# Issue order of the first adaLN modulation product and the first LayerNorm mean on the tensor engine

A Trainium2 kernel in raw Bass, reviewed for correctness before it was run.

## The reference

~~~python
import numpy as np
import jax
import jax.numpy as jnp
def _softmax(x, axis=-1):
    return jax.nn.softmax(x, axis=axis)
def _gelu(x):
    return jax.nn.gelu(x, approximate=True)
def _silu(x):
    return jax.nn.silu(x)
def _sigmoid(x):
    return jax.nn.sigmoid(x)
def _layernorm(x, axis=-1, eps=1e-05):
    m = jnp.mean(x, axis=axis, keepdims=True)
    v = jnp.var(x, axis=axis, keepdims=True)
    return (x - m) / jnp.sqrt(v + eps)
def _scatter_add(tgt, idx, src, axis=0):
    return tgt.at[idx].add(src)
def _segment_sum(src, seg, n):
    return jax.ops.segment_sum(src, seg, n)
kernel_name = 'mk_cond_resid_d2_seqx_r8_1a7272'
def setup_inputs(seed: int=0):
    np.random.seed(seed)
    _w = jnp.asarray
    def _rec_inputs():
        import jax
        import jax.numpy as jnp
        _rk = jax.random.key(seed)
        x = -0.000125 + 0.9999 * jax.random.normal(jax.random.fold_in(_rk, 1), (32, 32, 256), jnp.float32)
        _lenS = 32 - jax.random.randint(jax.random.fold_in(_rk, 7), (32,), 0, max(1, 32 // 4) + 1, jnp.int32)
        _lenS2 = 32 - jax.random.randint(jax.random.fold_in(_rk, 8), (32,), 0, max(1, 32 // 4) + 1, jnp.int32)
        cond_2048 = 0.000782532 + 0.100527 * jax.random.normal(jax.random.fold_in(_rk, 11), (32, 256), jnp.float32)
        return (x, cond_2048)
    x, cond_2048 = _rec_inputs()
    def _L0_cond_setup():
        import jax, jax.numpy as jnp
        import numpy as np
        key = jax.random.key(seed)
        k1, k2 = jax.random.split(key)
        B, T, C, K = (4, 512, 256, 4)
        x = jax.random.normal(k1, (B, T, C), dtype=jnp.float32)
        w = jax.random.normal(k2, (K, 1, C), dtype=jnp.float32) * 0.1
        return {'x': x, 'w': w}
    _L0_cond_all = _L0_cond_setup()
    _L0_cond_in = {k: v for k, v in _L0_cond_all.items() if k in ()}
    del _L0_cond_all
    def _L1_cond_setup():
        import jax, jax.numpy as jnp
        import numpy as np
        DIM = 256
        H = 16
        DH = 128
        INNER = H * DH
        MLP = 4 * DIM
        B, T = (2, 256)
        EPS = 1e-06
        def _ln(x):
            mu = jnp.mean(x, axis=-1, keepdims=True)
            var = jnp.var(x, axis=-1, keepdims=True)
            return (x - mu) * jax.lax.rsqrt(var + EPS)
        key = jax.random.key(seed)
        ks = jax.random.split(key, 12)
        s = 0.02
        return {'x': jax.random.normal(ks[0], (B, T, DIM), jnp.float32), 'timestep_embed': jax.random.normal(ks[1], (B, DIM), jnp.float32), 'ada_w': jax.random.normal(ks[2], (DIM, 6 * DIM), jnp.float32) * s, 'ada_b': jnp.zeros((6 * DIM,), jnp.float32), 'qkv_w': jax.random.normal(ks[3], (DIM, 3 * INNER), jnp.float32) * s, 'qkv_b': jnp.zeros((3 * INNER,), jnp.float32), 'out_w': jax.random.normal(ks[4], (INNER, DIM), jnp.float32) * s, 'out_b': jnp.zeros((DIM,), jnp.float32), 'ffn_w1': jax.random.normal(ks[5], (DIM, MLP), jnp.float32) * s, 'ffn_b1': jnp.zeros((MLP,), jnp.float32), 'ffn_w2': jax.random.normal(ks[6], (MLP, DIM), jnp.float32) * s, 'ffn_b2': jnp.zeros((DIM,), jnp.float32)}
    _L1_cond_all = _L1_cond_setup()
    _L1_cond_in = {k: v for k, v in _L1_cond_all.items() if k in ('ada_w', 'ada_b', 'qkv_w', 'qkv_b', 'out_w', 'out_b', 'ffn_w1', 'ffn_b1', 'ffn_w2', 'ffn_b2')}
    del _L1_cond_all
    return {'x': x, 'cond_2048': cond_2048, 'L1_cond_ada_w': _L1_cond_in['ada_w'], 'L1_cond_ada_b': _L1_cond_in['ada_b'], 'L1_cond_qkv_w': _L1_cond_in['qkv_w'], 'L1_cond_qkv_b': _L1_cond_in['qkv_b'], 'L1_cond_out_w': _L1_cond_in['out_w'], 'L1_cond_out_b': _L1_cond_in['out_b'], 'L1_cond_ffn_w1': _L1_cond_in['ffn_w1'], 'L1_cond_ffn_b1': _L1_cond_in['ffn_b1'], 'L1_cond_ffn_w2': _L1_cond_in['ffn_w2'], 'L1_cond_ffn_b2': _L1_cond_in['ffn_b2']}
def reference(x, cond_2048, L1_cond_ada_w, L1_cond_ada_b, L1_cond_qkv_w, L1_cond_qkv_b, L1_cond_out_w, L1_cond_out_b, L1_cond_ffn_w1, L1_cond_ffn_b1, L1_cond_ffn_w2, L1_cond_ffn_b2):
    import jax
    import jax.numpy as jnp
    def _L0_cond_ref(x, w):
        import jax, jax.numpy as jnp
        import numpy as np
        K = w.shape[0]
        C = x.shape[-1]
        y = jax.lax.conv_general_dilated(x, w, window_strides=(1,), padding=[(K - 1, 0)], dimension_numbers=('NHC', 'HIO', 'NHC'), feature_group_count=C)
        return y
    def _L1_cond_ref(x, timestep_embed, ada_w, ada_b, qkv_w, qkv_b, out_w, out_b, ffn_w1, ffn_b1, ffn_w2, ffn_b2):
        import jax, jax.numpy as jnp
        import numpy as np
        DIM = 256
        H = 16
        DH = 128
        INNER = H * DH
        MLP = 4 * DIM
        B, T = (2, 256)
        EPS = 1e-06
        def _ln(x):
            mu = jnp.mean(x, axis=-1, keepdims=True)
            var = jnp.var(x, axis=-1, keepdims=True)
            return (x - mu) * jax.lax.rsqrt(var + EPS)
        Bc, Tc, D = x.shape
        ada = (timestep_embed @ ada_w + ada_b)[:, None, :]
        shift1, scale1, gate1, shift2, scale2, gate2 = jnp.split(ada, 6, axis=-1)
        x1 = _ln(x) * (1.0 + scale1) + shift1
        qkv = (x1 @ qkv_w + qkv_b).reshape(Bc, Tc, 3, H, DH)
        q, k, v = (qkv[:, :, 0], qkv[:, :, 1], qkv[:, :, 2])
        scale = DH ** (-0.5)
        attn = jnp.einsum('bthd,bshd->bhts', q, k) * scale
        attn = jax.nn.softmax(attn, axis=-1)
        attn_out = jnp.einsum('bhts,bshd->bthd', attn, v).reshape(Bc, Tc, INNER)
        attn_out = attn_out @ out_w + out_b
        x = x + gate1 * attn_out
        x2 = _ln(x) * (1.0 + scale2) + shift2
        h = jax.nn.gelu(x2 @ ffn_w1 + ffn_b1, approximate=False)
        x = x + gate2 * (h @ ffn_w2 + ffn_b2)
        return x
    x = x + _L0_cond_ref(x, cond_2048[:, None, :])
    x = x + _L1_cond_ref(x, cond_2048, L1_cond_ada_w, L1_cond_ada_b, L1_cond_qkv_w, L1_cond_qkv_b, L1_cond_out_w, L1_cond_out_b, L1_cond_ffn_w1, L1_cond_ffn_b1, L1_cond_ffn_w2, L1_cond_ffn_b2)
    return x
_drawn_inputs = setup_inputs
def setup_inputs(seed=0):
    import zlib
    import numpy as np
    out = dict(_drawn_inputs(seed))
    spreads = {'L1_cond_ada_b': (0.0, 0.8),
     'L1_cond_qkv_b': (0.0, 0.8),
     'L1_cond_out_b': (0.0, 2.0),
     'L1_cond_ffn_b1': (0.0, 0.8),
     'L1_cond_ffn_b2': (0.0, 2.0)}
    factors = {'L1_cond_ada_w': 8.0,
     'L1_cond_qkv_w': 8.0,
     'L1_cond_out_w': 8.0,
     'L1_cond_ffn_w1': 8.0,
     'L1_cond_ffn_w2': 8.0}
    for name, (base, spread) in spreads.items():
        noise = np.random.default_rng([zlib.crc32(name.encode()), seed]).standard_normal(out[name].shape)
        drawn = base * np.exp(spread * noise) if base else spread * noise
        out[name] = jnp.asarray(drawn.astype(out[name].dtype))
    for name, factor in factors.items():
        out[name] = (out[name] * factor).astype(out[name].dtype)
    return out
~~~

## The kernel before

This version passed the check below.

Parts that the change does not touch are left out, as marked.

~~~python
from contextlib import ExitStack
import concourse.bass as bass
from concourse import mybir
F32 = mybir.dt.float32
F32R = mybir.dt.float32r
ALU = mybir.AluOpType
ACT = mybir.ActivationFunctionType
AX_X = mybir.AxisListType.X
P = 128
HALVES = 2
EPS = 1e-6
def cond_resid_block_kernel(nc, x, cond, ada_w, ada_b, qkv_w, qkv_b, out_w, out_b,
                            ffn_w1, ffn_b1, ffn_w2, ffn_b2, out):
    B, T, C = x.shape
    TOK = B * T
    CT = C // P
    INNER = out_w.shape[0]
    NH = INNER // P
    GH = 4
    NG = NH // GH
    HT = TOK // HALVES
    HB = B // HALVES
    TG = HT // P
    QB = P // T
    MLP = ffn_w1.shape[1]
    MT = MLP // P
    ADA = ada_w.shape[1] // P
    SCALE = float(P) ** -0.5
    PIECE = 512
    UNIT_BANKS = 2 * GH + TG
    assert T == 32 and HT == PIECE and GH * P == PIECE and CT == 2 and MT == 8
    B_QKV, B_ADA = 0, 3 * NH
    B_OUT = B_ADA + ADA
    B_F1 = B_OUT + CT
    B_F2 = B_F1 + MT
    NBIAS = B_F2 + CT
    SHIFT1, SCALE1, GATE1, SHIFT2, SCALE2, GATE2 = range(6)
    ADA1 = 2 * CT
    PE_LAGS = [[0] + list(range(6, 17)), [0] + list(range(3, 18)), [0] + list(range(8, 16))]
    DVE_LAGS = [[j for j in range(1, T) if j not in lags] for lags in PE_LAGS]
    DIAG_LAGS = PE_LAGS[0] + sorted(set(PE_LAGS[1] + PE_LAGS[2]) - set(PE_LAGS[0]))
    ND = len(DIAG_LAGS) * CT
    DVE_STEPS = [sum(CT * (len(d) + 1) for d in DVE_LAGS[:n]) for n in range(4)]
    CHUNKS = [(0, HT // 2), (HT // 2, HT // 2), (HT, HT)]
    NC = len(CHUNKS)
    NORMS = CHUNKS + [(0, HT), (HT, HT)]
    with ExitStack() as ctx:
        def sb(name, shape, dt=F32):
            return ctx.enter_context(nc.sbuf_tensor(name, shape, dt))
        def sem(name):
            return ctx.enter_context(nc.semaphore(name))
# ... lines 52 to 81 left out
        with nc.sbuf_tensor("diag", [P, ND, P], F32) as diag, \
                nc.sbuf_tensor("adaw", [P, CT, ada_w.shape[1]], F32) as adaw:
# ... lines 84 to 93 left out
        banks = [ctx.enter_context(nc.psum_tensor(f"bank{i}", [P, 512], F32)) for i in range(8)]
        PB, S_BANK, OB, YB = banks[0:3], banks[3], banks[4:6], banks[6:8]
# ... lines 96 to 106 left out
        s_cpe, s_cdve = sem("conv_pe_done"), sem("conv_dve_steps")
        s_adap, s_adat = sem("ada_product"), sem("ada_steps")
        s_in, s_mean, s_xm, s_sq = sem("ln_input"), sem("ln_mean"), sem("ln_centred"), sem("ln_squares")
        s_var, s_ve, s_rs, s_rb = sem("ln_var"), sem("ln_var_eps"), sem("ln_rstd"), sem("ln_rstd_spread")
# ... lines 111 to 134 left out
        def ln_in(n, ct):
            return part(xc if n < NC else yacc, ct, NORMS[n])
        def ln_c(n, ct):
            return part(yacc if n < NC else x0, ct, NORMS[n])
        def ln_sq(n, ct):
            if n < NC:
                return part(x0, ct, NORMS[n])
            return half(x0, ct, 1) if n == NC else sq2[:, ct, :]
        CONV_BANKS = [PB[0:2], YB, YB]
        STAT_BANK = [S_BANK, S_BANK, S_BANK, YB[0], OB[0]]
        RSTD_BANK = [S_BANK, S_BANK, S_BANK, S_BANK, OB[0]]
        ADA_PARTS = [(0, ADA1), (ADA1, 2 * ADA1), (2 * ADA1, ADA)]
        ADA_BANKS = [PB[2], PB[0], PB[1]]
        ADA_STEPS = [1, 3, 4]
        ALL, FRONT, BACK = slice(0, HT), slice(0, HT // 2), slice(HT // 2, HT)
# ... lines 150 to 156 left out
        def _(sp):
# ... lines 158 to 187 left out
            for i in range(4):
                sp.wait_ge(s_wlo, 8 * (NG - 1) + 2 * i + 2)
                dst = raw[:, 1024 * i:1024 * (i + 1)]
                if i < 2:
                    sp.dma_start(dst, w1_v[:, i, :]).then_inc(s_raw[i], 16)
                else:
                    sp.dma_start(dst.rearrange("p (k n) -> p k n", k=4), w2_v[:, 4 * (i - 2):4 * (i - 1), :])\
                        .then_inc(s_raw[i], 16)
# ... lines 196 to 250 left out
        def _(a):
            a.dma_start(crow[:, :], cond).then_inc(s_row[0], 16)
            def high_parts(hg, pieces):
                first = isinstance(hg, int) and hg == 0
                for p in pieces:
                    cols = slice(PIECE * p, PIECE * (p + 1))
                    if p % 2 == 0:
                        a.wait_ge(s_raw[p // 2], hg * 16 + 16)
                        if not first:
                            if p < 6:
                                a.wait_ge(s_proj, hg * 24 - 8 + 4 * (p // 2))
                            else:
                                a.wait_ge(s_y, hg * 4)
                    a.activation(wh[:, cols], raw[:, cols], ACT.Copy).then_inc(s_whi, 1)
# ... lines 265 to 279 left out
            def group_biases(hg, first, count):
                if not (isinstance(hg, int) and hg == 0):
                    if first == 0:
                        a.wait_ge(s_ev, hg * 24)
                    else:
                        a.wait_ge(s_ohi, hg * 8)
                    a.sem_inc(s_bgfree, 1)
# ... lines 287 to 308 left out
            def evac(hg, u, j):
                a.wait_ge(s_proj, hg * 24 + (12 * u + j + 1))
                src = PB[j % 3][:, :]
                if j < 2 * GH:
                    dst = (q_sb if j < GH else k_sb)[:, j % GH, :]
                    a.activation(dst, src, ACT.Identity, bias=bg[:, j // GH, j % GH:j % GH + 1])\
                        .then_inc(s_ev, 1)
                else:
                    a.activation(v_sb[:, u, j - 2 * GH, :], src, ACT.Copy).then_inc(s_ev, 1)
            def evac_chunk(j):
# ... lines 319 to 321 left out
                if i < 4:
                    for h in range(2):
                        head = 2 * (i % 2) + h
                        m = a.activation((q_sb if i < 2 else k_sb)[:, head, t0:t0 + nt],
                                         PB[j % 3][:, nt * h:nt * (h + 1)], ACT.Identity,
                                         bias=bg[:, i // 2, head:head + 1])
                    m.then_inc(s_ev, 1)
                else:
                    a.activation(v_sb[:, 0, t0 // P + i - 4, :], PB[j % 3][:, :], ACT.Copy).then_inc(s_ev, 1)
            def exps(hg, u):
# ... lines 332 to 416 left out
        def _(v):
# ... lines 418 to 423 left out
            def conv(n, i0, i1):
                for i in range(i0, i1):
                    j = DVE_LAGS[n][i]
                    for ct in range(CT):
# ... lines 428 to 430 left out
                        if i == 0:
                            v.scalar_tensor_tensor(out=acc[:, :, j:], in0=xs[:, :, :T - j], scalar=w,
                                                   in1=xs[:, :, j:], op0=ALU.mult, op1=ALU.add).then_inc(s_cdve, 1)
                            v.tensor_copy(acc[:, :, 0:j], xs[:, :, 0:j]).then_inc(s_cdve, 1)
                        else:
                            v.wait_ge(s_cdve, DVE_STEPS[n] + (2 * (ct + 1) if i == 1 else CT * i + ct + 1))
                            v.scalar_tensor_tensor(out=acc[:, :, j:], in0=xs[:, :, :T - j], scalar=w,
                                                   in1=acc[:, :, j:], op0=ALU.mult, op1=ALU.add).then_inc(s_cdve, 1)
# ... lines 439 to 451 left out
            def scale_up(n):
                for ct in range(CT):
                    v.wait_ge(s_sq, CT * n + ct + 1)
                    c = by_batch(ln_c(n, ct))
                    v.tensor_tensor(c, c, ada(SCALE1 if n < NC else SCALE2, ct, NORMS[n]), ALU.mult)\
                        .then_inc(s_sc, 1)
            def var_eps(n):
                v.wait_ge(s_var, n + 1)
                if n < 2:
                    nt = NORMS[n][1] // P
                    v.tensor_scalar(ve[:, 0:nt], STAT_BANK[n][:, 0:nt], EPS, None, ALU.add).then_inc(s_ve, 1)
                else:
                    v.transpose(vt[:, :, :], STAT_BANK[n][:, 0:P].rearrange("p (k r) -> p k r", r=T))\
                        .then_inc(s_vt, 1)
                    v.wait_ge(s_vt, n - 1)
                    v.tensor_scalar(ve[:, :], vt[:, :, 0:1].rearrange("p k r -> p (k r)"), EPS, None, ALU.add)\
                        .then_inc(s_ve, 1)
            def norm(n):
# ... lines 470 to 474 left out
            def shift(n):
                for ct in range(CT):
                    v.wait_ge(s_mod, CT * n + ct + 1)
                    c = by_batch(ln_c(n, ct))
                    v.tensor_tensor(c, c, ada(SHIFT1 if n < NC else SHIFT2, ct, NORMS[n]), ALU.add)\
                        .then_inc(s_x1f, 1)
            def x1_low(n):
                for ct in range(CT):
                    v.wait_ge(s_hi, CT * n + ct + 1)
                    v.tensor_tensor(part(x1l, ct, NORMS[n]), ln_c(n, ct),
                                    part(x1h, ct, NORMS[n]).bitcast(F32), ALU.subtract).then_inc(s_lo, 1)
            def modulation(i):
                (m0, m1), n = ADA_PARTS[i], ADA_PARTS[i][1] - ADA_PARTS[i][0]
                v.wait_ge(s_adap, i + 1)
                v.tensor_tensor(adaT[:, m0:m1, :], ADA_BANKS[i][:, 0:n * B].rearrange("p (m b) -> p m b", b=B),
                                bT[:, B_ADA + m0:B_ADA + m1].unsqueeze(2).to_broadcast([P, n, B]),
                                ALU.add).then_inc(s_adat, 1)
            def one_plus(i, scale):
                v.wait_ge(s_adat, ADA_STEPS[i])
                sc = adaT[:, CT * scale:CT * (scale + 1), :]
                v.tensor_scalar(sc, sc, 1.0, None, ALU.add).then_inc(s_adat, 1)
                v.wait_ge(s_adat, ADA_STEPS[i] + 1)
            def softmax_front(hg, u):
# ... lines 498 to 523 left out
            def o_low(hg, prev, heads):
                group = hg if prev >= 0 else hg - 1
                for h in heads:
                    v.wait_ge(s_ohi, hg * 8 + (4 * prev + h + 1))
# ... lines 528 to 531 left out
            def add_y(hg, prev, first=False):
                hn = prev % 2
                for ct in range(CT):
                    v.wait_ge(s_y, hg * 4 + (2 * prev + ct + 1))
                    if first:
                        v.tensor_copy(half(yacc, ct, hn), YB[ct][:, :]).then_inc(s_ya, 1)
                    else:
                        v.wait_ge(s_ya, hg * 4 + (2 * prev + ct - 3))
                        v.tensor_tensor(half(yacc, ct, hn), half(yacc, ct, hn), YB[ct][:, :], ALU.add)\
                            .then_inc(s_ya, 1)
            def unit(hg, u, first_y=False):
                o_low(hg, u - 1, range(GH))
                add_y(hg, u - 1, first_y)
                softmax_front(hg, u)
                softmax_back(hg, u)
            v.wait_ge(s_cond, 1)
            v.wait_ge(s_xe[0], CT)
            conv(0, 0, len(DVE_LAGS[0]))
            conv_sum(0)
            centre(0)
            v.wait_ge(s_btc, 1)
            modulation(0)
            one_plus(0, SCALE1)
            v.wait_ge(s_xe[1], CT)
            conv(1, 0, 1)
            var_eps(0)
            scale_up(0)
            conv(1, 1, 3)
            norm(0)
            shift(0)
            conv(1, 3, 5)
            x1_low(0)
            conv(1, 5, len(DVE_LAGS[1]))
            conv_sum(1)
            v.wait_ge(s_xe[2], CT)
            conv(2, 0, 1)
            centre(1)
            conv(2, 1, 2)
            scale_up(1)
            var_eps(1)
            conv(2, 2, 4)
            norm(1)
            shift(1)
            conv(2, 4, 5)
            x1_low(1)
            conv(2, 5, len(DVE_LAGS[2]))
            softmax_front(0, 0)
            softmax_probs(0, 0)
            v.wait_ge(s_zero, 1)
            softmax_transpose(0, 0)
            conv_sum(2)
            centre(2)
            o_low(0, 0, (0, 1))
            scale_up(2)
            var_eps(2)
            o_low(0, 0, (2,))
            norm(2)
            shift(2)
            o_low(0, 0, (3,))
            x1_low(2)
            modulation(1)
            modulation(2)
            add_y(0, 0, first=True)
            one_plus(2, SCALE2)
            softmax_front(0, 1)
            softmax_back(0, 1)
            unit(1, 0, first_y=True)
            unit(1, 1)
            with v.Fori(2, NG - 1) as hg:
                unit(hg, 0)
                unit(hg, 1)
            unit(NG - 1, 0)
            def residual(n):
                span = NORMS[NC + n]
                for ct in range(CT):
                    v.wait_ge(s_ya, 2 * (2 * (NG - 1) + n) + ct + 1)
                    y = by_batch(half(yacc, ct, n))
                    v.scalar_tensor_tensor(out=y, in0=y, scalar=bT[:, B_OUT + ct:B_OUT + ct + 1],
                                           in1=ada(GATE1, ct, span), op0=ALU.add, op1=ALU.mult).then_inc(s_res, 1)
                for ct in range(CT):
                    v.wait_ge(s_res, CT * n + ct + 1)
                    v.tensor_tensor(half(yacc, ct, n), half(yacc, ct, n), half(xc, ct, n), ALU.add)\
                        .then_inc(s_in, 1)
            def residual_sum(n):
                for ct in range(CT):
                    v.wait_ge(s_in, CT * (NC + n) + ct + 1)
                    v.tensor_tensor(half(xc, ct, n), half(xc, ct, n), half(yacc, ct, n), ALU.add)\
                        .then_inc(s_xs, 1)
            o_low(NG - 1, 0, range(GH))
            add_y(NG - 1, 0)
            residual(0)
            softmax_front(NG - 1, 1)
            centre(3)
            softmax_back(NG - 1, 1)
            var_eps(3)
            scale_up(3)
            o_low(NG, -1, (0, 1))
            norm(3)
            o_low(NG, -1, (2,))
            shift(3)
            o_low(NG, -1, (3,))
            x1_low(3)
            add_y(NG, -1)
            residual(1)
            def hidden_low(n, m):
                v.wait_ge(s_hhi, MT * n + m + 1)
                v.tensor_tensor(hl[:, m, :], hf[:, m % 4, :], hh[:, m, :].bitcast(F32), ALU.subtract)\
                    .then_inc(s_hlo[1], 1)
            hidden_low(0, 1)
            centre(4)
            hidden_low(0, 3)
            scale_up(4)
            var_eps(4)
            residual_sum(0)
            hidden_low(0, 5)
            norm(4)
            shift(4)
            hidden_low(0, 7)
            x1_low(4)
            residual_sum(1)
            def gated(piece):
                n, ct, bank, toks = FFN2_PIECES[piece]
                span = (n * HT + toks.start, toks.stop - toks.start)
                dst = part(x0, ct, span)
                v.wait_ge(s_f2, piece + 1)
                v.scalar_tensor_tensor(out=by_batch(dst), in0=by_batch(bank),
                                       scalar=bT[:, B_F2 + ct:B_F2 + ct + 1],
                                       in1=ada(GATE2, ct, span), op0=ALU.add, op1=ALU.mult)\
                    .then_inc(s_gt, 1)
                v.wait_ge(s_gt, piece + 1)
                v.wait_ge(s_xs, CT * n + ct + 1)
                v.tensor_tensor(dst, dst, part(xc, ct, span), ALU.add).then_inc(s_fin, 1)
            def store_copy(n):
                v.wait_ge(s_ft, 2 * n + 1)
                v.tensor_copy(otok[:, 0, 2 * n, :], S_BANK[:, :]).then_inc(s_fe[0], 1)
            gated(0)
            gated(1)
            for m in (1, 3, 5, 7):
                hidden_low(1, m)
            store_copy(0)
            gated(2)
            gated(3)
            gated(4)
            store_copy(1)
        @block.tensor
        def _(pe):
            pe.wait_ge(s_const, 1)
            pe.wait_ge(s_row[0], 16)
            for ct in range(CT):
                m = pe.transpose(S_BANK[:, B * ct:B * (ct + 1)], crow[:, ct * P:(ct + 1) * P], ident[0:B, 0:B])
            m.then_inc(s_condt, 1)
            for n in range(2):
                t0, nt = CHUNKS[n][0] // P, CHUNKS[n][1] // P
                pe.wait_ge(s_x[n], 16)
                for ct in range(CT):
                    for t in range(nt):
                        c0 = ct * nt * P + t * P
                        m = pe.transpose(OB[n][:, c0:c0 + P], xtok[:, t0 + t, ct * P:(ct + 1) * P], ident[:, :])
                m.then_inc(s_xt, 1)
            def conv(n, i0, i1):
                nt, last = CHUNKS[n][1], len(PE_LAGS[n]) - 1
                for i in range(i0, i1):
                    j = PE_LAGS[n][i]
                    for ct in range(CT):
                        d = DIAG_LAGS.index(j)
                        pe.wait_ge(s_diag[ct], d + 1)
                        xs = by_batch(part(x0, ct, CHUNKS[n]))
                        dst = by_batch(CONV_BANKS[n][ct][:, 0:nt])
                        m = pe.matmul(dst[:, :, j:], diag[:, CT * d + ct, :], xs[:, :, :T - j],
                                      start=(i == 0), stop=(i == last))
                        if i == last:
                            m.then_inc(s_cpe, 1)
            def mean(n):
                pe.wait_ge(s_const, 2)
                pe.wait_ge(s_in, CT * (n + 1))
                for ct in range(CT):
                    m = pe.matmul(STAT_BANK[n][:, 0:NORMS[n][1]], ones[:, :], ln_in(n, ct),
                                  start=(ct == 0), stop=(ct == CT - 1))
                m.then_inc(s_mean, 1)
            def var(n):
                pe.wait_ge(s_sq, CT * (n + 1))
                if n < 2:
                    for t in range(NORMS[n][1] // P):
                        for ct in range(CT):
                            m = pe.matmul(STAT_BANK[n][:, t:t + 1], ln_sq(n, ct)[:, t * P:(t + 1) * P],
                                          ones[:, 0:1], start=(ct == 0), stop=(ct == CT - 1))
                else:
                    for ct in range(CT):
                        for t in range(TG):
                            m = pe.matmul(STAT_BANK[n][T * t:T * (t + 1), 0:P], ones[:, 0:T],
                                          ln_sq(n, ct)[:, t * P:(t + 1) * P], start=(ct == 0), stop=(ct == CT - 1))
                m.then_inc(s_var, 1)
            def spread(n):
                pe.wait_ge(s_rs, n + 1)
                for k in range(NORMS[n][1] // P):
                    if n < 2:
                        dst = RSTD_BANK[n][:, k * P:(k + 1) * P]
                    else:
                        dst = RSTD_BANK[n][:, :].rearrange("p (t k r) -> p k t r", t=TG, r=T)[:, k]
                    m = pe.matmul(dst, rs[:, k:k + 1].to_broadcast([P, P]), ident[:, :], start=True, stop=True)
                m.then_inc(s_rb, 1)
            def modulation(i, half_of=None):
                m0, m1 = ADA_PARTS[i]
                mid = (m0 + m1) // 2
                for c in (range(m0, m1), range(m0, mid), range(mid, m1))[0 if half_of is None else half_of + 1]:
                    for kt in range(CT):
                        m = pe.matmul(ADA_BANKS[i][:, (c - m0) * B:(c - m0 + 1) * B],
                                      adaw[:, kt, c * P:(c + 1) * P], condT[:, kt, :],
                                      start=(kt == 0), stop=(kt == CT - 1))
                if half_of != 0:
                    m.then_inc(s_adap, 1)
            pe.wait_ge(s_xe[0], CT)
            conv(0, 0, 4)
            pe.wait_ge(s_x[2], 16)
            for ct in range(CT):
                for t in range(TG):
                    m = pe.transpose(YB[ct][:, t * P:(t + 1) * P], xtok[:, TG + t, ct * P:(ct + 1) * P], ident[:, :])
                m.then_inc(s_xt, 1)
            conv(0, 4, 8)
            pe.wait_ge(s_row[1], 16 * 5)
            pe.transpose(PB[2][:, 0:NBIAS], rows[:, :], ident[0:NBIAS, 0:NBIAS]).then_inc(s_bt, 1)
            conv(0, 8, len(PE_LAGS[0]))
            pe.wait_ge(s_adaw[0], 16)
            pe.wait_ge(s_btc, 1)
            modulation(0, 0)
            mean(0)
            modulation(0, 1)
            pe.wait_ge(s_xe[1], CT)
            pe.wait_ge(s_xe[2], CT)
            conv(1, 0, 1)
            var(0)
            conv(1, 1, 4)
            spread(0)
            conv(1, 4, len(PE_LAGS[1]))
            def three(dst, w_cols, act, start, stop):
                a_hi, a_lo = act
                pe.matmul(dst, wl[:, w_cols], a_hi, start=start, stop=False)
                pe.matmul(dst, wh[:, w_cols], a_lo, start=False, stop=False)
                return pe.matmul(dst, wh[:, w_cols], a_hi, start=False, stop=stop)
            def v_tile(dst, t0):
                tk = slice(t0, t0 + P)
                for kt in range(CT):
                    wc = slice(2048 + PIECE * kt, 2048 + PIECE * (kt + 1))
                    pe.matmul(dst, x1l[:, kt, tk], wh[:, wc], start=(kt == 0), stop=False)
                    pe.matmul(dst, x1h[:, kt, tk], wl[:, wc], start=False, stop=False)
                    m = pe.matmul(dst, x1h[:, kt, tk], wh[:, wc], start=False, stop=(kt == CT - 1))
                return m
            def project(hg, u, js):
                toks = slice(u * HT, (u + 1) * HT)
                for j in js:
                    if j % GH == 0:
                        pe.wait_ge(s_wlo, hg * 8 + (2 * (j // GH) + 2))
                    pe.wait_ge(s_ev, hg * 24 + (12 * u + j - 2))
                    dst = PB[j % 3][:, :]
                    if j < 2 * GH:
                        for kt in range(CT):
                            c0 = 1024 * (j // GH) + PIECE * kt + P * (j % GH)
                            m = three(dst, slice(c0, c0 + P), (x1h[:, kt, toks], x1l[:, kt, toks]),
                                      kt == 0, kt == CT - 1)
                    else:
                        m = v_tile(dst, u * HT + P * (j - 2 * GH))
                    m.then_inc(s_proj, 1)
            def project_chunk(chunk, banks_of):
                t0, nt = CHUNKS[chunk]
                toks = slice(t0, t0 + nt)
                for i in banks_of:
                    j = 6 * chunk + i
                    if i % 2 == 0:
                        pe.wait_ge(s_wlo, i + 2)
                    if j >= 3:
                        pe.wait_ge(s_ev, j - 2)
                    if i < 4:
                        for h in range(2):
                            for kt in range(CT):
                                c0 = 1024 * (i // 2) + PIECE * kt + P * (2 * (i % 2) + h)
                                m = three(PB[j % 3][:, nt * h:nt * (h + 1)], slice(c0, c0 + P),
                                          (x1h[:, kt, toks], x1l[:, kt, toks]), kt == 0, kt == CT - 1)
                    else:
                        m = v_tile(PB[j % 3][:, :], t0 + P * (i - 4))
                    m.then_inc(s_proj, 1)
            def scores(hg, u):
                pe.wait_ge(s_ev, hg * 24 + (12 * u + (2 * GH if not (isinstance(hg, int) and hg + u == 0) else 10)))
                if not (isinstance(hg, int) and hg + u == 0):
                    pe.wait_ge(s_sd, hg * 2 + u)
                for h in range(GH):
                    for t in range(TG):
                        for b in range(QB):
                            c = t * P + b * T
                            m = pe.matmul(S_BANK[b * T:(b + 1) * T, (t * GH + h) * T:(t * GH + h + 1) * T],
                                          q_sb[:, h, c:c + T], k_sb[:, h, c:c + T], start=True, stop=True)
                m.then_inc(s_s, 1)
            def attend(hg, prev, h, first=False):
                hn = prev % 2
                if h == 0:
                    pe.wait_ge(s_pt, hg * 8 + (4 * prev + 4))
                    pe.wait_ge(s_ev, hg * 24 + (12 * prev + 12))
                if not (first and h < 2):
                    pe.wait_ge(s_olo, hg * 8 + (4 * prev + h - 1))
                for t in range(TG):
                    m = pe.matmul(OB[h % 2][:, t * P:(t + 1) * P], v_sb[:, hn, t, h * P:(h + 1) * P],
                                  pt[:, hn, t, h, :], start=True, stop=True)
                m.then_inc(s_pv, 1)
            def out_proj(hg, prev, h, first=False):
                pe.wait_ge(s_olo, hg * 8 + (4 * prev + h + 1))
                if h == 0:
                    pe.wait_ge(s_wlo, (hg if prev >= 0 else hg - 1) * 8 + 8)
                    if not first:
                        pe.wait_ge(s_ya, hg * 4 + 2 * prev)
                for ct in range(CT):
                    c0 = 3072 + C * h + P * ct
                    m = three(YB[ct][:, :], slice(c0, c0 + P), (oh[:, h, :], ol[:, h, :]), h == 0, h == GH - 1)
                    if h == GH - 1:
                        m.then_inc(s_y, 1)
            def unit(hg, u, last=False):
                project(hg, u, range(0, 4))
                attend(hg, u - 1, 0)
                attend(hg, u - 1, 1)
                project(hg, u, (4,))
                attend(hg, u - 1, 2)
                out_proj(hg, u - 1, 0)
                attend(hg, u - 1, 3)
                for h in (1, 2, 3):
                    out_proj(hg, u - 1, h)
                project(hg, u, (5, 6, 7, 8))
                scores(hg, u)
                if last:
                    mean(3)
                project(hg, u, (9, 10, 11))
                if last:
                    var(3)
            pe.wait_ge(s_lo, CT)
            pe.wait_ge(s_adat, 2)
            project_chunk(0, (0,))
            mean(1)
            project_chunk(0, (1, 2))
            var(1)
            project_chunk(0, (3,))
            spread(1)
            project_chunk(0, (4, 5))
            conv(2, 0, 4)
            pe.wait_ge(s_lo, CT * 2)
            project_chunk(1, range(0, 5))
            scores(0, 0)
            project_chunk(1, (5,))
            conv(2, 4, len(PE_LAGS[2]))
            pe.wait_ge(s_adaw[1], 16)
            pe.wait_ge(s_ev, UNIT_BANKS)
            modulation(1)
            pe.wait_ge(s_sd, 1)
            mean(2)
            attend(0, 0, 0, True)
            attend(0, 0, 1, True)
            var(2)
            modulation(2)
            attend(0, 0, 2, True)
            out_proj(0, 0, 0, True)
            spread(2)
            attend(0, 0, 3, True)
            for h in (1, 2, 3):
                out_proj(0, 0, h, True)
            pe.wait_ge(s_lo, CT * 3)
            pe.wait_ge(s_adat, ADA_STEPS[2])
            project(0, 1, range(0, 9))
            scores(0, 1)
            project(0, 1, (9, 10, 11))
            with pe.Fori(1, NG - 1) as hg:
                unit(hg, 0)
                unit(hg, 1)
            unit(NG - 1, 0)
            unit(NG - 1, 1, last=True)
            attend(NG, -1, 0)
            attend(NG, -1, 1)
            pe.wait_ge(s_sd, 2 * NG)
            spread(3)
            attend(NG, -1, 2)
            out_proj(NG, -1, 0)
            attend(NG, -1, 3)
            for h in (1, 2, 3):
                out_proj(NG, -1, h)
            def ffn1(n, tiles):
                if 0 in tiles:
                    pe.wait_ge(s_lo, CT * (NC + n + 1))
                    pe.wait_ge(s_wlo, 8 * NG + 4)
                toks = slice(n * HT, (n + 1) * HT)
                for i in tiles:
                    if i >= 3 or n:
                        pe.wait_ge(s_hf, MT * n + max(i - 2, 0))
                    for kt in range(CT):
                        c0 = MLP * kt + P * i
                        m = three(PB[i % 3][:, :], slice(c0, c0 + P), (x1h[:, kt, toks], x1l[:, kt, toks]),
                                  kt == 0, kt == CT - 1)
                    m.then_inc(s_f1, 1)
            def ffn2(piece, k):
                n, ct, bank, toks = FFN2_PIECES[piece]
                pe.wait_ge(s_hlo[k % 2], (MT * n + k) // 2 + 1)
                c0 = 2048 + C * k + P * ct
                m = three(bank, slice(c0, c0 + P), (hh[:, k, toks], hl[:, k, toks]), k == 0, k == MT - 1)
                if k == MT - 1:
                    m.then_inc(s_f2, 1)
            def result_transposes(n, pair):
                pe.wait_ge(s_fin, CT * (n + 1) + n * pair)
                bank = (S_BANK, OB[1])[pair]
                if n:
                    pe.wait_ge(s_fe[pair], n)
                for i in range(2):
                    for ct in range(CT):
                        t = 2 * pair + i
                        m = pe.transpose(bank[:, C * i + P * ct:C * i + P * (ct + 1)],
                                         half(x0, ct, n)[:, t * P:(t + 1) * P], ident[:, :])
                m.then_inc(s_ft, 1)
            ffn1(0, range(0, 4))
            mean(4)
            ffn1(0, range(4, 6))
            var(4)
            ffn1(0, range(6, 8))
            spread(4)
            pe.wait_ge(s_wlo, 8 * NG + 8)
            pe.wait_ge(s_ya, 4 * NG)
            for k in range(MT):
                ffn2(0, k)
                ffn2(1, k)
            ffn1(1, range(MT))
            result_transposes(0, 0)
            result_transposes(0, 1)
            for piece in (2, 3):
                for k in range(MT):
                    ffn2(piece, k)
# ... lines 959 to 963 left out
_INS = ['x', 'cond_2048', 'L1_cond_ada_w', 'L1_cond_ada_b', 'L1_cond_qkv_w', 'L1_cond_qkv_b', 'L1_cond_out_w',
        'L1_cond_out_b', 'L1_cond_ffn_w1', 'L1_cond_ffn_b1', 'L1_cond_ffn_w2', 'L1_cond_ffn_b2']
_OUTS = [((32, 32, 256), 'float32')]
def kernel(**inputs):
# ... lines 968 to 973 left out
    for name in _INS:
        a = _np.ascontiguousarray(inputs[name])
        arrays[f"in_{name}_dram"] = a
        args.append(nc.dram_tensor(f"in_{name}_dram", a.shape, _mybir.dt.from_np(a.dtype), kind="ExternalInput").ap())
    for i, (shape, dtype) in enumerate(_OUTS):
        dt = _mybir.dt.from_np(_np.dtype(dtype))
        args.append(nc.dram_tensor(f"out_{i}_dram", shape, dt, kind="ExternalOutput").ap())
# ... lines 981 to 985 left out
~~~

## The change

The tensor engine computes the first third of the adaLN projection, shift1 and scale1 for all 32 batches, into a spare PSUM bank while the vector engine finishes the first convolution chunk. The change drops the split of that product into two halves around the first LayerNorm mean. `modulation(0)` now runs as one uninterrupted group of matmuls that signals `s_adap`, and `mean(0)` follows it. The helper loses its `half_of` argument, so all three parts are issued in the same way.

~~~diff
--- before.py
+++ after.py
@@ -729,18 +729,16 @@
                     else:
                         dst = RSTD_BANK[n][:, :].rearrange("p (t k r) -> p k t r", t=TG, r=T)[:, k]
                     m = pe.matmul(dst, rs[:, k:k + 1].to_broadcast([P, P]), ident[:, :], start=True, stop=True)
                 m.then_inc(s_rb, 1)
-            def modulation(i, half_of=None):
+            def modulation(i):
                 m0, m1 = ADA_PARTS[i]
-                mid = (m0 + m1) // 2
-                for c in (range(m0, m1), range(m0, mid), range(mid, m1))[0 if half_of is None else half_of + 1]:
+                for c in range(m0, m1):
                     for kt in range(CT):
                         m = pe.matmul(ADA_BANKS[i][:, (c - m0) * B:(c - m0 + 1) * B],
                                       adaw[:, kt, c * P:(c + 1) * P], condT[:, kt, :],
                                       start=(kt == 0), stop=(kt == CT - 1))
-                if half_of != 0:
-                    m.then_inc(s_adap, 1)
+                m.then_inc(s_adap, 1)
             pe.wait_ge(s_xe[0], CT)
             conv(0, 0, 4)
             pe.wait_ge(s_x[2], 16)
             for ct in range(CT):
@@ -752,11 +750,10 @@
             pe.transpose(PB[2][:, 0:NBIAS], rows[:, :], ident[0:NBIAS, 0:NBIAS]).then_inc(s_bt, 1)
             conv(0, 8, len(PE_LAGS[0]))
             pe.wait_ge(s_adaw[0], 16)
             pe.wait_ge(s_btc, 1)
-            modulation(0, 0)
+            modulation(0)
             mean(0)
-            modulation(0, 1)
             pe.wait_ge(s_xe[1], CT)
             pe.wait_ge(s_xe[2], CT)
             conv(1, 0, 1)
             var(0)
~~~

## The check

The check is the build for the chip, then a run in the instruction-level simulator with its race detector on. The run must end, and the outputs must be finite and agree with the reference within bounds. The ways it can end:

A. it passes
B. a data race: two accesses to the same memory (SBUF, PSUM or DRAM) that nothing orders, a PSUM bank conflict among them
C. a semaphore race: a wait that different increments can meet, or an increment or clear that is not ordered with a wait and can change what the wait sees
D. deadlock or hang: instructions wait on each other for ever, whether the build finds the cycle, the simulator stops, or the run times out
E. NaN or inf turns up in an output or on the way
F. wrong values: finite, but they differ from the reference by more than the check allows
G. a read of memory that was never written or still holds another tile's data, or an access out of bounds
H. the build refuses the kernel: no space, an operand or instruction that the hardware rules do not allow, or a check of the builder such as low-precision accumulation
I. the chip stops the program with an error

## The review, before the run

The tensor queue was: wait `s_adaw[0]`, wait `s_btc`, columns c=0,1, `mean(0)`, columns c=2,3 with the `s_adap` increment. It is now: the same two waits, c=0..3 with the increment, then `mean(0)`. Two things move. The matmuls for c=2,3 run before the wait `pe.wait_ge(s_in, CT * (n + 1))`, and `s_adap` reaches 1 before the mean.

**PB[2], the least trusted place.** `ADA_BANKS[0]` is PB[2], which first holds the bias transpose `PB[2][:, 0:NBIAS]`. NBIAS is 48+12+2+8+2 = 72. Columns c=0,1 write 0:64 and c=2,3 write 64:128. So bias columns 64:72 are overwritten only by the matmuls that moved, and those no longer sit behind the `s_in` wait. What protects them is `pe.wait_ge(s_btc, 1)`, which still comes before the whole product. The copy into `bT` is in a part left out. However, the vector engine reads `bT[:, B_ADA + m0:B_ADA + m1]` on that same count. The earlier version also already wrote this bank straight after that wait, so a copy still in flight would have been a bank conflict then. Safe unless the copy is split in an odd way.

**PB[2] afterwards.** The vector engine reads it after `v.wait_ge(s_adap, i + 1)`. The next PE write is bank 2 of `project_chunk(0, ...)`, behind `pe.wait_ge(s_adat, 2)`, which counts that read plus `one_plus(0, SCALE1)`. Unchanged. The chunk-0 convolution uses PB[0:2], not this bank.

**adaw and condT.** The first half read all of `condT` (both kt) after the same waits, so the second half needs nothing new there. The adaw columns 256:512 rest on `pe.wait_ge(s_adaw[0], 16)`. The vector chain behind `s_in` shows no wait on that load, so the old position gave no extra protection.

**S_BANK.** `mean(0)` writes columns 0:256 over the transposed cond. Its `s_in` wait is kept. `s_in` comes from `conv_sum(0)`, which the vector engine issues after `v.wait_ge(s_cond, 1)`. The mean's reader takes `s_mean`. `var(0)` rewrites the bank only after `s_sq`, which follows centring. None of these uses `s_adap` to show that the mean is finished.

**An earlier s_adap.** The visible waiter is the vector engine's `modulation`, issued after `centre(0)`, which already needs the mean. The wait is now met sooner and releases nothing early. Hidden code could wait on `s_adap` to reuse adaw. That would need the last part, count 3, whose position is unchanged.

**Counts.** `s_adap` gets one increment per call: `modulation(0)`, `(1)`, `(2)` give 1, 2, 3, against waits of 1, 2, 3. Only PE increments it. No visible caller passes `half_of` any more.

**Deadlock.** `modulation` has no wait inside it, and its two preceding waits already stood before `mean(0)`. `conv_sum(0)` needs the PE convolution, which is issued earlier. The vector engine needs `s_mean` and then `s_adap`, and PE can produce both without it beyond `s_in`. No new cycle.

**Accumulation flags.** Each c uses `start=(kt == 0)` and its kt=1 matmul follows at once. The PSUM page of the Trainium skill says a starting matmul clears the written-bits of the bank without clearing data. Finished column groups therefore keep their values. `mean(0)` is in another bank.

**Numerics and legality.** The matmuls, operands, column ranges and order of additions are identical. No shape, dtype or allocation changes. The cost is at most a somewhat later mean.

A 96%, B 1.5%, C 0.5%, D 0.7%, E 0.2%, F 0.5%, G 0.3%, H 0.2%, I 0.1%

Forecast: A

## The result

The version passed the check.

## Which parts matter

Each of these was run through the same check:

- the change without its part at lines 733 to 736 (from `def modulation(i, half_of=None):`) of the kernel before: passed the check

## Why

The change leaves the matmuls alone and moves two column groups in the tensor queue. Before, the order was c=0,1, then `mean(0)`, then c=2,3 with the `s_adap` increment. After, it is c=0 to 3 with the increment, then `mean(0)`. Operands, destination columns and the order of additions within each column group are the same, so the values have no reason to move.

**The bias rows in PB[2].** `pe.transpose(PB[2][:, 0:NBIAS], ...)` fills columns 0 to 71, since NBIAS is 48 + 12 + 2 + 8 + 2 = 72. The product for c writes columns 32c to 32c + 31, so c=2 covers the last eight bias columns. Those matmuls used to sit behind the `s_in` wait inside `mean(0)`, and now they do not. They did not need it, because `pe.wait_ge(s_btc, 1)` still stands before the whole product. The first half already overwrote columns 0 to 63 right after that same wait in the passing version. Moving the call above the `s_btc` wait would be the slip that breaks this: the product could then overwrite biases before they are copied out (not run).

**The increment of `s_adap`.** The old guard `if half_of != 0:` kept the first half from signalling. The new code makes one call per part and one increment per call, so the counts are 1, 2, 3 against `v.wait_ge(s_adap, i + 1)`. The slip here would be to keep both half calls with the unconditional `m.then_inc(s_adap, 1)`. The first half would then meet the vector engine's wait for its read of 128 columns with only 64 of them written by the product, and every later count would be one too high (not run).

**The run with a part left out.** With lines 733 to 736 kept as they were, the helper still has `half_of=None`, `mid` and the choice of ranges. The calls are now `modulation(0)`, `modulation(1)` and `modulation(2)`, so the choice always gives `range(m0, m1)`. That is the same instruction stream as the full change, and it passed. It shows that the rewritten signature and loop header carry no behaviour of their own; it says nothing separate about the new order.

**Inputs of the moved matmuls.** They read `adaw` under `pe.wait_ge(s_adaw[0], 16)`, and `condT`, which c=0 already read for both values of kt in the old order. Neither gains a requirement from running earlier.

**Reuse of the bank.** PE next writes PB[2] in `project_chunk(0, ...)`, after `pe.wait_ge(s_adat, 2)`. The vector engine raises `s_adat` once in `modulation(0)` and once in `one_plus(0, SCALE1)`, so its read of the bank comes first. This is unchanged.

**Accumulation.** Each c starts with `start=(kt == 0)` and closes at once with kt=1. A start by the next c cannot spoil a finished column group, because its data stays and nothing adds to it again. `mean(0)` runs in `S_BANK`, a different bank, so the order of the two groups does not matter there either.

**Progress.** `modulation` contains no wait, and the two waits before it stood before `mean(0)` in the old order too. PE therefore reaches `mean(0)` under the same conditions as before.

What the evidence does not settle: the copy that raises `s_btc`, the loads that raise `s_adaw[0]`, and the bodies of `conv_sum` and `centre` are in parts left out. Whether the new order is faster or slower is not shown.

## On a chip

The pass does not show whether delaying `mean(0)` behind the second half of the product costs or saves time on a chip; nothing shown measures it. For PSUM, the page "PSUM — Partial Sum Buffer" says a starting matmul clears the written-bits of the bank in the quadrants it writes but keeps the data it does not overwrite, and the code closes each column group before the next begins, so the new order should hold there too.

## The review in hindsight

The forecast was right. The deciding step was the one on PB[2]: it worked out that bias columns 64:72 lie under the moved matmuls, and then found that "What protects them is `pe.wait_ge(s_btc, 1)`, which still comes before the whole product." Comparing with the first half, which already wrote the bank straight after that wait, gave the point the passing version as support; the review still left open a copy "split in an odd way", since the copy is not printed.

The count of `s_adap` as 1, 2, 3 was the other needed step, since removing the guard changes which calls signal. The run with the old helper lines kept agrees with that reading, as it issues the same instructions.

Three supporting statements, that `s_in` comes from `conv_sum(0)`, that `centre(0)` already needs the mean and that `s_sq` follows centring, rest on bodies that are not printed. They are likely from the semaphore names, but the printed lines do not prove them.

## What to carry to other kernels

When instructions move ahead of a wait on the same engine, list what they write and read, and check that each hazard is still held, for instance by a wait that still stands before them, rather than only by the one they jumped. When a split call is merged, recount the increments per call against every wait on that semaphore, because a guard such as `if half_of != 0:` decides both how many increments there are and after which instructions they come. For a helper rewrite, compare the instruction streams first, and argue about each instruction that differs or moves.
